# Layer 3 nucleus mask: tie handling shared with ScalarE, the turned-U buffer moved, and an earlier start for the second mask pass

A Trainium2 kernel in raw Bass, reviewed for correctness before it was run.

## The reference

~~~python
import numpy as np
import jax
import jax.numpy as jnp
def _softmax(x, axis=-1):
    return jax.nn.softmax(x, axis=axis)
def _gelu(x):
    return jax.nn.gelu(x, approximate=True)
def _silu(x):
    return jax.nn.silu(x)
def _sigmoid(x):
    return jax.nn.sigmoid(x)
def _layernorm(x, axis=-1, eps=1e-05):
    m = jnp.mean(x, axis=axis, keepdims=True)
    v = jnp.var(x, axis=axis, keepdims=True)
    return (x - m) / jnp.sqrt(v + eps)
def _scatter_add(tgt, idx, src, axis=0):
    return tgt.at[idx].add(src)
def _segment_sum(src, seg, n):
    return jax.ops.segment_sum(src, seg, n)
kernel_name = 'mk_adj_preln_d4_adj_r2_af1c97'
def setup_inputs(seed: int=0):
    np.random.seed(seed)
    _w = jnp.asarray
    def _rec_inputs():
        import jax
        import jax.numpy as jnp
        _gk = jax.random.key(seed)
        x = 7.22e-05 + 1 * jax.random.normal(jax.random.fold_in(_gk, 1), (1354, 256), jnp.float32)
        _w = (1.0 + jnp.arange(1354, dtype=jnp.float32)) ** (-0.5)
        _w = _w / _w.mean()
        _pij = jnp.clip(0.00295421 * _w[:, None] * _w[None, :], 0.0, 1.0)
        _a = jax.random.uniform(jax.random.fold_in(_gk, 2), (1354, 1354)) < _pij
        _a = jnp.logical_or(_a, jnp.eye(1354, dtype=bool))
        _af = _a.astype(jnp.float32)
        _af = _af * jax.random.uniform(jax.random.fold_in(_gk, 3), (1354, 1354), jnp.float32, 0.05, 1)
        adj = _af
        return (x, adj)
    x, adj = _rec_inputs()
    def _L0_gnn_setup():
        import jax, jax.numpy as jnp
        import numpy as np
        N = 8192
        IN_F = 256
        OUT_F = 256
        key = jax.random.key(seed)
        k1, k2, k3, k4, k5 = jax.random.split(key, 5)
        stdv = 1.0 / np.sqrt(OUT_F)
        inp = {'input': jax.random.normal(k1, (N, IN_F), dtype=jnp.float32), 'adj': jax.random.uniform(k2, (N, N), dtype=jnp.float32), 'weight': jax.random.uniform(k3, (IN_F, OUT_F), dtype=jnp.float32, minval=-stdv, maxval=stdv), 'learnable_diag_1': 0.01 * jax.random.normal(k4, (IN_F,), dtype=jnp.float32), 'bias': jax.random.uniform(k5, (OUT_F,), dtype=jnp.float32, minval=-stdv, maxval=stdv)}
        return inp
    _L0_gnn_all = _L0_gnn_setup()
    _L0_gnn_in = {k: v for k, v in _L0_gnn_all.items() if k in ('weight', 'learnable_diag_1', 'bias')}
    del _L0_gnn_all
    def _L1_gnn_setup():
        import jax, jax.numpy as jnp
        import numpy as np
        N = 3072
        D_IN = 256
        D_OUT = 256
        DENSITY = 0.005
        key = jax.random.key(seed)
        ks = jax.random.split(key, 12)
        x = jax.random.normal(ks[0], (N, D_IN), dtype=jnp.float32)
        adj_a = (jax.random.uniform(ks[1], (N, N)) < DENSITY).astype(jnp.float32)
        adj_b = (jax.random.uniform(ks[2], (N, N)) < DENSITY).astype(jnp.float32)
        W_sa = jax.random.normal(ks[3], (D_IN, D_OUT), dtype=jnp.float32) * (1.414 / np.sqrt(D_IN + D_OUT))
        a_sa = jax.random.normal(ks[4], (1, 2 * D_OUT), dtype=jnp.float32) * (1.414 / np.sqrt(1 + 2 * D_OUT))
        stdv = 1.0 / np.sqrt(D_OUT)
        W_gcnb = jax.random.uniform(ks[5], (D_IN, D_OUT), minval=-stdv, maxval=stdv, dtype=jnp.float32)
        b_gcnb = jax.random.uniform(ks[6], (D_OUT,), minval=-stdv, maxval=stdv, dtype=jnp.float32)
        s = 1.0 / np.sqrt(2 * D_IN)
        Wa = jax.random.uniform(ks[7], (1, 2 * D_IN), minval=-s, maxval=s, dtype=jnp.float32)
        ba = jax.random.uniform(ks[8], (1,), minval=-s, maxval=s, dtype=jnp.float32)
        Wb = jax.random.uniform(ks[9], (1, 2 * D_IN), minval=-s, maxval=s, dtype=jnp.float32)
        bb = jax.random.uniform(ks[10], (1,), minval=-s, maxval=s, dtype=jnp.float32)
        return {'x': x, 'adj_a': adj_a, 'adj_b': adj_b, 'W_sa': W_sa, 'a_sa': a_sa, 'W_gcnb': W_gcnb, 'b_gcnb': b_gcnb, 'Wa': Wa, 'ba': ba, 'Wb': Wb, 'bb': bb}
    _L1_gnn_all = _L1_gnn_setup()
    _L1_gnn_in = {k: v for k, v in _L1_gnn_all.items() if k in ('W_sa', 'a_sa', 'W_gcnb', 'b_gcnb', 'Wa', 'ba', 'Wb', 'bb')}
    del _L1_gnn_all
    def _L2_gnn_setup():
        import jax, jax.numpy as jnp
        import numpy as np
        N = 4096
        D = 256
        L = 2
        NEG_SLOPE = 0.01
        def _gat_layer(x, W, adj):
            proj = x @ W
            Wh, Ws = jnp.split(proj, 2, axis=-1)
            scores = Wh @ Ws.T
            a = jax.nn.softmax(scores, axis=-1) * adj
            out = a @ Wh
            out = out + x
            return jax.nn.leaky_relu(out, NEG_SLOPE)
        key = jax.random.key(seed)
        k1, k2, k3 = jax.random.split(key, 3)
        inputs = jax.random.normal(k1, (N, D), dtype=jnp.float32)
        adj = jax.random.randint(k2, (N, N), 0, 2).astype(jnp.float32)
        W_stack = jax.random.normal(k3, (L, D, 2 * D), dtype=jnp.float32) * (1.0 / np.sqrt(D))
        return {'inputs': inputs, 'adj': adj, 'W_stack': W_stack}
    _L2_gnn_all = _L2_gnn_setup()
    _L2_gnn_in = {k: v for k, v in _L2_gnn_all.items() if k in ('W_stack',)}
    del _L2_gnn_all
    def _L3_gnn_setup():
        import jax, jax.numpy as jnp
        import numpy as np
        N, D_IN, D_ATTN, STEPS, P_NUC, TAU = (2048, 256, 64, 2, 0.9, 1.0)
        LN_EPS = 1e-05
        def _xavier(key, shape):
            fan_in, fan_out = (shape[-2], shape[-1])
            lim = np.sqrt(6.0 / (fan_in + fan_out))
            return jax.random.uniform(key, shape, jnp.float32, -lim, lim)
        def _adj_from_feats(Xa, W1, W2, W3):
            Q = Xa @ W1
            K = Xa @ W3
            logits = Q @ W2 @ K.T / TAU
            idx = jnp.argsort(-logits, axis=1)
            vals = jnp.take_along_axis(logits, idx, axis=1)
            csum = jnp.cumsum(jax.nn.softmax(vals, axis=1), axis=1)
            k_i = jnp.sum(csum < P_NUC, axis=1) + 1
            ranks = jnp.arange(logits.shape[1])[None, :]
            keep_sorted = ranks < k_i[:, None]
            inv = jnp.argsort(idx, axis=1)
            keep = jnp.take_along_axis(keep_sorted, inv, axis=1)
            masked = jnp.where(keep, logits, -jnp.inf)
            return jax.nn.softmax(masked, axis=1)
        key = jax.random.key(seed)
        ks = jax.random.split(key, 9)
        return {'X': jax.random.normal(ks[0], (N, D_IN), jnp.float32), 'S': jax.random.uniform(ks[1], (N, N), jnp.float32), 'W1': _xavier(ks[2], (D_IN, D_ATTN)), 'W2': _xavier(ks[3], (D_ATTN, D_ATTN)), 'W3': _xavier(ks[4], (D_IN, D_ATTN)), 'U1': _xavier(ks[5], (STEPS, D_IN, D_IN)), 'U2': _xavier(ks[6], (STEPS, D_IN, D_IN)), 'U3': _xavier(ks[7], (STEPS, D_IN, D_IN)), 'gamma': jnp.ones((D_IN,), jnp.float32), 'beta': jnp.zeros((D_IN,), jnp.float32)}
    _L3_gnn_all = _L3_gnn_setup()
    _L3_gnn_in = {k: v for k, v in _L3_gnn_all.items() if k in ('W1', 'W2', 'W3', 'U1', 'U2', 'U3', 'gamma', 'beta')}
    del _L3_gnn_all
    return {'x': x, 'adj': adj, 'L0_gnn_weight': _L0_gnn_in['weight'], 'L0_gnn_learnable_diag_1': _L0_gnn_in['learnable_diag_1'], 'L0_gnn_bias': _L0_gnn_in['bias'], 'L1_gnn_W_sa': _L1_gnn_in['W_sa'], 'L1_gnn_a_sa': _L1_gnn_in['a_sa'], 'L1_gnn_W_gcnb': _L1_gnn_in['W_gcnb'], 'L1_gnn_b_gcnb': _L1_gnn_in['b_gcnb'], 'L1_gnn_Wa': _L1_gnn_in['Wa'], 'L1_gnn_ba': _L1_gnn_in['ba'], 'L1_gnn_Wb': _L1_gnn_in['Wb'], 'L1_gnn_bb': _L1_gnn_in['bb'], 'L2_gnn_W_stack': _L2_gnn_in['W_stack'], 'L3_gnn_W1': _L3_gnn_in['W1'], 'L3_gnn_W2': _L3_gnn_in['W2'], 'L3_gnn_W3': _L3_gnn_in['W3'], 'L3_gnn_U1': _L3_gnn_in['U1'], 'L3_gnn_U2': _L3_gnn_in['U2'], 'L3_gnn_U3': _L3_gnn_in['U3'], 'L3_gnn_gamma': _L3_gnn_in['gamma'], 'L3_gnn_beta': _L3_gnn_in['beta']}
def reference(x, adj, L0_gnn_weight, L0_gnn_learnable_diag_1, L0_gnn_bias, L1_gnn_W_sa, L1_gnn_a_sa, L1_gnn_W_gcnb, L1_gnn_b_gcnb, L1_gnn_Wa, L1_gnn_ba, L1_gnn_Wb, L1_gnn_bb, L2_gnn_W_stack, L3_gnn_W1, L3_gnn_W2, L3_gnn_W3, L3_gnn_U1, L3_gnn_U2, L3_gnn_U3, L3_gnn_gamma, L3_gnn_beta):
    import jax
    import jax.numpy as jnp
    def _L0_gnn_ref(input, adj, weight, learnable_diag_1, bias):
        import jax, jax.numpy as jnp
        import numpy as np
        N = 8192
        IN_F = 256
        OUT_F = 256
        e1 = jnp.matmul(adj, input)
        e2 = e1 * (learnable_diag_1 + 1.0)
        return jnp.matmul(input - e2, weight) + bias
    def _L1_gnn_ref(x, adj_a, adj_b, W_sa, a_sa, W_gcnb, b_gcnb, Wa, ba, Wb, bb):
        import jax, jax.numpy as jnp
        import numpy as np
        N = 3072
        D_IN = 256
        D_OUT = 256
        DENSITY = 0.005
        type_sum_a = adj_a @ x
        type_sum_b = adj_b @ x
        attn_a = jax.nn.sigmoid(jnp.concatenate([type_sum_a, x], axis=1) @ Wa.T + ba)
        attn_b = jax.nn.sigmoid(jnp.concatenate([type_sum_b, x], axis=1) @ Wb.T + bb)
        h = x @ W_sa
        Hd = h.shape[1]
        s_left = h @ a_sa[0, :Hd]
        s_right = h @ a_sa[0, Hd:]
        scores = s_left[:, None] + s_right[None, :]
        e = jnp.where(adj_a != 0, jnp.exp(-jax.nn.leaky_relu(scores, 0.01)), 0.0)
        attn = e / (jnp.sum(e, axis=1, keepdims=True) + 1e-05)
        x_a = attn @ h
        x_b = adj_b @ (x @ W_gcnb) + b_gcnb
        return jax.nn.sigmoid(attn_a * x_a + attn_b * x_b)
    def _L2_gnn_ref(inputs, adj, W_stack):
        import jax, jax.numpy as jnp
        import numpy as np
        N = 4096
        D = 256
        L = 2
        NEG_SLOPE = 0.01
        def _gat_layer(x, W, adj):
            proj = x @ W
            Wh, Ws = jnp.split(proj, 2, axis=-1)
            scores = Wh @ Ws.T
            a = jax.nn.softmax(scores, axis=-1) * adj
            out = a @ Wh
            out = out + x
            return jax.nn.leaky_relu(out, NEG_SLOPE)
        x = inputs
        for l in range(W_stack.shape[0]):
            x = _gat_layer(x, W_stack[l], adj)
        return x
    def _L3_gnn_ref(X, S, W1, W2, W3, U1, U2, U3, gamma, beta):
        import jax, jax.numpy as jnp
        import numpy as np
        N, D_IN, D_ATTN, STEPS, P_NUC, TAU = (2048, 256, 64, 2, 0.9, 1.0)
        LN_EPS = 1e-05
        def _xavier(key, shape):
            fan_in, fan_out = (shape[-2], shape[-1])
            lim = np.sqrt(6.0 / (fan_in + fan_out))
            return jax.random.uniform(key, shape, jnp.float32, -lim, lim)
        def _adj_from_feats(Xa, W1, W2, W3):
            Q = Xa @ W1
            K = Xa @ W3
            logits = Q @ W2 @ K.T / TAU
            idx = jnp.argsort(-logits, axis=1)
            vals = jnp.take_along_axis(logits, idx, axis=1)
            csum = jnp.cumsum(jax.nn.softmax(vals, axis=1), axis=1)
            k_i = jnp.sum(csum < P_NUC, axis=1) + 1
            ranks = jnp.arange(logits.shape[1])[None, :]
            keep_sorted = ranks < k_i[:, None]
            inv = jnp.argsort(idx, axis=1)
            keep = jnp.take_along_axis(keep_sorted, inv, axis=1)
            masked = jnp.where(keep, logits, -jnp.inf)
            return jax.nn.softmax(masked, axis=1)
        n = X.shape[0]
        S = S + jnp.eye(n, dtype=X.dtype)
        Rf = S / jnp.clip(S.sum(axis=1, keepdims=True), 1e-12)
        Rb = S / jnp.clip(S.sum(axis=0), 1e-12)[:, None]
        Xf, Xb, Xa = (X, X, X)
        Z = jnp.zeros_like(X)
        for s in range(STEPS):
            A = _adj_from_feats(Xa, W1, W2, W3)
            Xf = Rf @ Xf
            Xb = Rb @ Xb
            Xa = A @ Xa
            Z = Z + (Xf @ U1[s] + Xb @ U2[s] + Xa @ U3[s])
        Y = X + Z
        mu = Y.mean(axis=-1, keepdims=True)
        var = Y.var(axis=-1, keepdims=True)
        return (Y - mu) / jnp.sqrt(var + LN_EPS) * gamma + beta
    h = jnp.maximum(_layernorm(x, axis=-1), 0.0)
    x = x + _L0_gnn_ref(h, adj, L0_gnn_weight, L0_gnn_learnable_diag_1, L0_gnn_bias)
    h = jnp.maximum(_layernorm(x, axis=-1), 0.0)
    x = x + _L1_gnn_ref(h, adj, adj, L1_gnn_W_sa, L1_gnn_a_sa, L1_gnn_W_gcnb, L1_gnn_b_gcnb, L1_gnn_Wa, L1_gnn_ba, L1_gnn_Wb, L1_gnn_bb)
    h = jnp.maximum(_layernorm(x, axis=-1), 0.0)
    x = x + _L2_gnn_ref(h, adj, L2_gnn_W_stack)
    h = jnp.maximum(_layernorm(x, axis=-1), 0.0)
    x = x + _L3_gnn_ref(h, adj, L3_gnn_W1, L3_gnn_W2, L3_gnn_W3, L3_gnn_U1, L3_gnn_U2, L3_gnn_U3, L3_gnn_gamma, L3_gnn_beta)
    return x
_drawn_inputs = setup_inputs
def setup_inputs(seed=0):
    import zlib
    import numpy as np
    out = dict(_drawn_inputs(seed))
    spreads = {'L3_gnn_gamma': (1.0, 0.2), 'L3_gnn_beta': (0.0, 0.1)}
    factors = {'L0_gnn_learnable_diag_1': 5.644,
     'L1_gnn_a_sa': 4.005,
     'L1_gnn_b_gcnb': 7.942,
     'L1_gnn_Wa': 3.981,
     'L2_gnn_W_stack': 4.307}
    for name, (base, spread) in spreads.items():
        noise = np.random.default_rng([zlib.crc32(name.encode()), seed]).standard_normal(out[name].shape)
        drawn = base * np.exp(spread * noise) if base else spread * noise
        out[name] = jnp.asarray(drawn.astype(out[name].dtype))
    for name, factor in factors.items():
        out[name] = (out[name] * factor).astype(out[name].dtype)
    return out
~~~

## The kernel before

This version passed the check below.

Parts that the change does not touch are left out, as marked.

~~~python
from contextlib import ExitStack
import concourse.bass as bass
from concourse import mybir
F32 = mybir.dt.float32
F32R = mybir.dt.float32r
U32 = mybir.dt.uint32
ALU = mybir.AluOpType
ACT = mybir.ActivationFunctionType
AX = mybir.AxisListType
P = 128
N = 1354
NT = -(-N // P)
NP = NT * P
D = 256
KB = D // P
BANK = 512
CHUNKS = [(c, min(BANK, N - c)) for c in range(0, N, BANK)]
LN_EPS = 1e-5
SLOPE = 0.01
P_NUC = 0.9
RT = 4
PIECES = [(0, 4), (4, 8), (8, NT)]
BASE_BITS = 0x38000000
TOP_BIT = 26
SEARCH_BITS = 27
COARSE_BITS = {"A0": 5, "A1": 8}
ACT_TILES = 4
T_BANKS = 5
T_FIRST = 2
DVE_TILES = NT - ACT_TILES
PJ = {name: NT * k for k, name in enumerate(["L0", "L1", "L2a", "L2b", "L3q", "L3a"])}
GA = {name: NT * k for k, name in enumerate(["L0", "L1b", "L1a", "L2a", "L2b", "A0", "A1"])}
STR = {name: NT * k for k, name in enumerate(["L2a", "L2b", "A0", "A1"])}
GAL1A = [GA["L1b"] + 2 * t + 2 for t in range(NT)]
GAL1B = [GA["L1b"] + 2 * t + 1 for t in range(NT)]
SCO = {name: NT * k for k, name in enumerate(["L2a", "L2b", "A0", "A1"])}
MSK = {name: NT * k for k, name in enumerate(["L1a", "L2a", "L2b"])}
KEEP = {name: NT * k for k, name in enumerate(["A0", "A1"])}
WPREP = {name: k + 1 for k, name in enumerate(["L0", "L1", "L1r", "L2a", "L2b", "L3q", "L3a"])}
NORM = {name: k + 1 for k, name in enumerate(["L0", "L1", "L2", "L3", "end"])}
def wait(eng, sem, value):
    if isinstance(value, int) and value <= 0:
        return
    eng.wait_ge(sem, value)
def pipeline(eng, *steps, peel=3, first=0, ring=2):
    def turn(t, place, static):
        for lag, step in steps:
# ... lines 48 to 52 left out
    if peel < NT:
        assert (NT - peel) % ring == 0
        with eng.Fori(peel, NT - ring + 1, ring) as t:
            for k in range(ring):
                turn(t + k, (peel + k) % ring, False)
# ... lines 58 to 64 left out
def each_tile(eng, step):
    with eng.Fori(0, NT, 1) as t:
        step(t)
def build(nc, x, adjT, w0, d0, b0, w_sa, a_sa, w_gc, b_gc, wa, ba, wb, bb, w_l2, w1, w2, w3, u1, u2, u3, gamma,
          beta, out):
    with ExitStack() as ctx:
        def sb(name, shape, dt=F32, at=ctx):
            return at.enter_context(nc.sbuf_tensor(name, shape, dt))
        def sem(name):
            return ctx.enter_context(nc.semaphore(name))
        X = sb("x_rows", [P, NT, D])
        H = sb("h_rows", [P, NT, D])
        Y = sb("y_rows", [P, NT, D])
        with ExitStack() as whole:
            F1 = sb("feat1", [P, NT, D + 3], F32, whole)
            F2 = sb("feat2", [P, NT, D + 1], F32, whole)
        with ExitStack() as whole:
            FG = sb("feat_fb", [P, NT, 2 * D], F32, whole)
        FH = sb("feat_hi", [P, NT, D + 2], F32R)
        FL = sb("feat_lo", [P, NT, D + 2], F32R)
        sb("feat_rest", [P, 16])
        with ExitStack() as whole:
            L1S = sb("e_strip", [P, 2, NP], F32, whole)
            ADJ = sb("adj_strip", [P, 2, NT, P], F32, whole)
        with ExitStack() as whole:
            UT = sb("u_turned_fb", [P, 2, 4 * KB, P], F32, whole)
        SH = sb("strip_hi_buf", [P, 2, NT, P], F32R)
        SL = sb("strip_lo_buf", [P, 2, NT, P], F32R)
        TMP = sb("tmp", [P, NP])
        with ExitStack() as whole:
            UW = sb("u_weights", [P, KB, 4 * D], F32, whole)
        WH = sb("w_hi_buf", [P, KB, 520], F32R)
        WL = sb("w_lo_buf", [P, KB, 520], F32R)
        W12 = sb("w12", [P, KB, 64])
        ident = sb("ident", [P, P])
        onezero = sb("onezero", [P, NT, 2])
        ticks = sb("ticks", [P, 48])
        bcast = sb("bcast", [P, D])
        stats = sb("stats", [P, NT, 6])
        mv = sb("mean_var", [P, NT, 2])
        var = sb("var_eps", [P, NT])
        std = sb("std", [P, NT])
        rstd = sb("rstd", [P, NT])
        nmr = sb("neg_mean_rstd", [P, NT])
        small = sb("small", [P, 33, NT])
        nmax, zsum, rz, rowsum, rrow, colsum, rcol = (small[:, k, :] for k in range(7))
        cut, mass, bits, cand, keep, zkept, rkept, target = (small[:, 7 + k, :] for k in range(8))
        den, rden, ra = (small[:, 15 + k, :] for k in range(3))
        nudged, relu_sum, sign_sum, upper, below, above, strict, ties, qlim, short, over, acc, open_, tied, bad = (
            small[:, 18 + k, :] for k in range(15))
        top8 = sb("top8", [P, 2, NT, 8])
        run9 = sb("run9", [P, 2, NT, 9])
        same_tile = sb("same_tile", [P, NT, 9])
        flags = sb("flags", [P, 3])
        real = sb("real_row", [P, 1])
        flag_i = sb("flag_int", [1, 3], U32)
        vab = sb("vab", [P, NT, 3])
        tab = sb("tab", [P, NT, 2])
        bab = sb("bab", [P, 2])
        d1 = sb("d1", [P, KB])
        hT_H = SH[:, 0, 0:KB * RT, :].rearrange("p (k r) i -> p k r i", k=KB)
        hT_L = SL[:, 0, 0:KB * RT, :].rearrange("p (k r) i -> p k r i", k=KB)
# ... lines 127 to 131 left out
        with ExitStack() as scope:
            AT = sb("adj_t", [P, NT, NP], F32, scope)
            with ExitStack() as s1:
                SLB = sb("s_left", [P, NP], F32, s1)
# ... lines 136 to 142 left out
            with ExitStack() as s2:
                TH = sb("whs_t_hi", [P, 4, NP], F32R, s2)
                TL = sb("whs_t_lo", [P, 4, NP], F32R, s2)
                QH = sb("q_hi", [P, 2, KB, P], F32R, s2)
                QL = sb("q_lo", [P, 2, KB, P], F32R, s2)
                vrow = sb("vrow", [P, D], F32, s2)
        with ExitStack() as scope:
            E = sb("e_rows", [P, NT, N], F32, scope)
            with ExitStack() as s4:
                TQH = sb("qk_t_hi", [P, 2, NP], F32R, s4)
                TQL = sb("qk_t_lo", [P, 2, NP], F32R, s4)
            with ExitStack() as s5:
                EQ = sb("is_tie", [P, NT, N], mybir.dt.uint8, s5)
                UR = sb("u_rows_fb", [P, 2, 2 * D], F32, s5)
            sb("qk_hold", [P, 4 * NP], F32, scope)
            AQH = sb("aq_hi", [P, 2, P], F32R, scope)
            AQL = sb("aq_lo", [P, 2, P], F32R, scope)
            VQH = sb("wqk_hi", [P, KB, D], F32R, scope)
            VQL = sb("wqk_lo", [P, KB, D], F32R, scope)
            UA = sb("u_rows_a", [P, NT, D], F32, scope)
            ET2 = sb("kept_tile", [P, NP], F32, scope)
            gam = sb("gamma_bcast", [P, D], F32, scope)
            bet = sb("beta_bcast", [P, D], F32, scope)
        tie_row = [L1S[:, b, 0:N] for b in range(2)]
        kept_t = [TMP[:, :], ET2[:, :]]
        SC = ctx.enter_context(nc.psum_tensor("scores", [P, 3 * BANK], F32))
        TP = ctx.enter_context(nc.psum_tensor("turned_ps", [P, 3 * BANK], F32))
        OUT = [ctx.enter_context(nc.psum_tensor(f"out{b}", [P, BANK], F32)) for b in range(2)]
        pbank = [[SC[:, 0:BANK], SC[:, BANK:2 * BANK], SC[:, 2 * BANK:]],
                 [OUT[0][:, :], OUT[1][:, :], TP[:, 2 * BANK:]]]
        TPS = TP[:, 0:NP].rearrange("p (j i) -> p j i", j=NT)
        turned_a = [ps[:, 0:NP].rearrange("p (j i) -> p j i", j=NT) for ps in (SC, TP)]
# ... lines 175 to 190 left out
        q_staged, scored, maxed, exped = (sem(n) for n in ("q_staged", "scored", "maxed", "exped"))
        strip_turned, masked, kept = sem("strip_turned"), sem("masked"), sem("kept")
        z_summed, scored_z, e_raw = sem("z_summed"), sem("lrelu_made"), sem("e_raw")
        gate_in, gate_out = sem("gate_in"), sem("gate_out")
        sig_out, x_l1 = sem("sig_out"), sem("x_l1")
        ld_u, ld_strip = sem("ld_u"), [sem(f"ld_strip_{b}") for b in range(2)]
        s_gathered, s_scaled, y_from_h = sem("s_gathered"), sem("s_scaled"), sem("y_from_h")
        t_gathered, t_scaled, t_turned, t_copied, t_product, t_done, flag_read = (sem(n) for n in (
            "t_gathered", "t_scaled", "t_turned", "t_copied", "t_product", "t_done", "flag_read"))
        cand_ready, act_step = sem("cand_ready"), sem("act_step")
        flag_ready, flag_sum = sem("flag_ready"), sem("flag_sum")
        general = {name: sem(f"general_{name}") for name in KEEP}
        tie_step = {name: sem(f"tie_step_{name}") for name in KEEP}
        second_look = {name: sem(f"second_look_{name}") for name in KEEP}
        pads = sem("pads")
        col_sums = sem("col_sums")
        dve_done = sem("dve_done")
        fin, x_beta = sem("final_rows"), sem("x_plus_beta")
        dve_mid, dve_tail, dve_seq = (sem(n) for n in ("dve_mid", "dve_tail", "dve_seq"))
        fin_a = sem("final_scaled")
        block = ctx.enter_context(nc.Block())
        def w_rows(w):
            return w.rearrange("(k p) n -> p k n", p=P)
        def jrows(tile):
            return tile[:, 0:NP].rearrange("p (j i) -> p j i", j=NT)
        def turned_bank(b):
            return TP[:, BANK * b:BANK * b + D].rearrange("p (k i) -> p k i", k=KB)
        def turned_width(t, r):
            if r % 2:
                return t * P - P, 2 * P
            if isinstance(t, int) and t == NT - 1:
                return t * P, P
            return None, 0
        def turned_products(t, r, banks):
            c, n = turned_width(t, r)
            return [(c, n, pbank[r // 2][1 + k][:, 0:2 * n].rearrange("p (k i) -> p k i", k=2),
                     slice(2 * k, 2 * k + 2)) for k in range(banks if n else 0)]
        def s_half(t):
            bank = pbank[0][t // 2] if t < 6 else TP[:, (t // 2 - 3) * BANK:(t // 2 - 2) * BANK]
            return bank[:, (t % 2) * D:(t % 2 + 1) * D]
        def t_bank(t):
# ... lines 232 to 237 left out
        def _(sp):
# ... lines 239 to 285 left out
            adj_strips(lambda t: [(s_gathered, NT - 1 + t)], range(T_FIRST), lambda t: NT + t)
            sp.wait_ge(strip_turned, SCO["A0"] + NT)
            sp.dma_start(raw[:, :, 0:D], w_rows(u3[0])).then_inc(ld_w, 16)
            sp.dma_start(raw[:, :, D:2 * D], w_rows(u3[1])).then_inc(ld_w, 16)
# ... lines 290 to 299 left out
        LD = {}
# ... lines 301 to 341 left out
        def _(act):
# ... lines 343 to 349 left out
            def stage_norm(p0):
                def step(t, r):
                    wait(act, turned, p0 + t - 3)
                    act.activation(rows_in[:, r:r + 1, :], X[:, bass.ds(t, 1), :], ACT.Relu,
                                   bias=nmr[:, bass.ds(t, 1)], scale=rstd[:, bass.ds(t, 1)]).then_inc(staged, 1)
                return step
            def stage_copy(p0, src):
                def step(t, r):
                    wait(act, turned, p0 + t - 3)
                    act.activation(rows_in[:, r:r + 1, :], src[:, bass.ds(t, 1), :], ACT.Copy).then_inc(staged, 1)
                return step
            def turn(p0):
# ... lines 362 to 377 left out
            def turned_part(dst, banks):
# ... lines 379 to 382 left out
                return part
            def copy_part(dst, bank, c0, n, scale=None):
                def part(t, r):
                    b = r % 2
# ... lines 387 to 397 left out
            def exp_l2(s0):
                def step(t, b):
                    wait(act, maxed, s0 + t + 1)
                    wait(act, strip_turned, s0 + t - 1)
                    act.activation(expt[b][:, 0:N], SC[:, 0:N], ACT.Exp, bias=nmax[:, bass.ds(t, 1)],
                                   accum_out=zsum[:, bass.ds(t, 1)]).then_inc(exped, 1)
                return step
            split_w("L0", WH[:, :, 0:2 * D], raw[:, :, 0:2 * D])
# ... lines 406 to 430 left out
            def exp_l1(t):
                act.wait_ge(scored_z, t + 1)
                act.activation(l1_strip[t % 3], l1_strip[t % 3], ACT.Exp, scale=-1.0).then_inc(e_raw, 1)
            def gate_l1(t):
                act.wait_ge(gate_in, t + 1)
                act.activation(tab[:, t, :], tab[:, t, :], ACT.Exp, scale=-1.0).then_inc(gate_out, 1)
            z_l1(0)
            for t in range(NT):
# ... lines 439 to 450 left out
            def norm_h(t, r=0):
                act.activation(H[:, bass.ds(t, 1), :], X[:, bass.ds(t, 1), :], ACT.Relu, bias=nmr[:, bass.ds(t, 1)],
                               scale=rstd[:, bass.ds(t, 1)]).then_inc(h_rows, 1)
            for name in ("L2a", "L2b"):
                if name == "L2b":
# ... lines 456 to 471 left out
            project_rows(
                PJ["L3q"], stage_norm(PJ["L3q"]), lambda t, r: act.activation(relu_sum[:, bass.ds(t, 1)], var[:, bass.ds(t, 1)], ACT.Copy),
                turned_part(lambda c, n: TQH[:, :, bass.ds(c, n)], 1), before=[(1, norm_h)])
            def exp_a(s0):
                def step(t, b):
                    wait(act, maxed, s0 + t + 1)
                    act.activation(E[:, bass.ds(t, 1), :], [SC, TP][b][:, 0:N], ACT.Exp, bias=nmax[:, bass.ds(t, 1)],
                                   accum_out=zsum[:, bass.ds(t, 1)]).then_inc(exped, 1)
                return step
            def coarse(name):
                out2 = UA[:, :, :].rearrange("p t d -> p (t d)")
                before = COARSE_BITS["A0"] if name == "A1" else 0
                with act.Fori(0, COARSE_BITS[name], 1) as i:
                    act.wait_ge(cand_ready, i + (before + 1))
                    for k in range(2 * ACT_TILES):
                        t = DVE_TILES + k // 2
                        if k >= 2:
                            act.wait_ge(act_step, i * (2 * ACT_TILES) + (before * 2 * ACT_TILES + k - 1))
                        act.activation(out2[:, (k % 2) * N:(k % 2 + 1) * N], E[:, t, :],
                                       [ACT.Relu, ACT.Sign][k % 2], bias=nudged[:, t:t + 1],
                                       accum_out=[relu_sum, sign_sum][k % 2][:, t:t + 1]).then_inc(act_step, 1)
            def strip_of_turned(name):
                def step(t, b):
                    wait(act, strip_turned, SCO[name] + t + 1)
                    wait(act, gathered, GA[name] + t - 1)
                    act.activation(ADJ[:, b, :, :], turned_a[b], ACT.Copy).then_inc(strip_hi, 1)
                return step
            def scale_s(t):
                act.wait_ge(s_gathered, min(t + 2 - t % 2, NT))
                act.activation(FG[:, t, 0:D], s_half(t), ACT.Copy, scale=rrow[:, t:t + 1])
                act.activation(FG[:, t, D:2 * D], s_half(t), ACT.Copy, scale=rcol[:, t:t + 1]).then_inc(s_scaled, 1)
            def scale_t(t):
                act.wait_ge(t_gathered, t + 1)
                if t >= 2:
                    act.wait_ge(t_turned, t - 1)
                act.activation(UR[:, t % 2, 0:D], t_bank(t)[:, 0:D], ACT.Copy, scale=rrow[:, t:t + 1])
                act.activation(UR[:, t % 2, D:2 * D], t_bank(t)[:, D:2 * D], ACT.Copy,
                               scale=rcol[:, t:t + 1]).then_inc(t_scaled, 1)
            def copy_t(t):
                act.wait_ge(t_turned, t + 1)
                if t >= 2:
                    act.wait_ge(t_product, t - 1)
                for b in range(2):
                    ins = act.activation(UT[:, t % 2, 2 * KB * b:2 * KB * (b + 1), :],
                                         OUT[b][:, :].rearrange("p (k i) -> p k i", k=2 * KB), ACT.Copy)
                ins.then_inc(t_copied, 1)
            def out_t(t):
                act.wait_ge(t_product, t + 1)
                act.activation(Y[:, t, :], t_z, ACT.Copy).then_inc(t_done, 1)
            def finish_t(t0, t1):
                scale_t(t0)
                for t in range(t0, t1):
                    if t + 1 < t1:
                        scale_t(t + 1)
                    copy_t(t)
                    out_t(t)
            pipeline(act, (0, exp_a(SCO["A0"])))
            coarse("A0")
            for t in range(NT):
                scale_s(t)
            finish_t(0, T_FIRST)
            act.wait_ge(projected, PJ["L3q"] + NT)
            pipeline(act, (0, strip_of_turned("A0")))
            split_w("L3a", WH[:, :, 0:2 * D], raw[:, :, 0:2 * D])
            act.wait_ge(gather_read, GA["A0"] + NT)
            act.wait_ge(w_lo, WPREP["L3a"])
            project_rows(
                PJ["L3a"], stage_copy(PJ["L3a"], UA), copy_part(lambda t: H[:, bass.ds(t, 1), :], 0, D, D),
                turned_part(lambda c, n: TQH[:, :, bass.ds(c, n)], 1))
            pipeline(act, (0, exp_a(SCO["A1"])))
            coarse("A1")
            finish_t(T_FIRST, NT)
            act.wait_ge(projected, PJ["L3a"] + NT)
            pipeline(act, (0, strip_of_turned("A1")))
            act.wait_ge(var_ready, NORM["end"])
            act.activation(std[:, :], var[:, :], ACT.Sqrt).then_inc(std_ready, 1)
            act.wait_ge(norm_ready, NORM["end"])
            def last(t):
                act.activation(Y[:, bass.ds(t, 1), :], Y[:, bass.ds(t, 1), :], ACT.Identity,
                               bias=nmr[:, bass.ds(t, 1)], scale=rstd[:, bass.ds(t, 1)]).then_inc(fin_a, 1)
            each_tile(act, last)
        @block.tensor
        def _(pe):
            def turn(p0):
                def step(t, r):
                    b = r % 2
# ... lines 558 to 653 left out
            def turn_l2(s0, m0):
                def step(t, b):
                    wait(pe, exped, s0 + t + 1)
                    wait(pe, masked, m0 + t)
                    for j in range(NT):
                        ins = pe.transpose(TP[:, j * P:(j + 1) * P], expt[b][:, j * P:(j + 1) * P], ident[:, :])
                    ins.then_inc(strip_turned, 1)
                return step
            def scores_a(s0):
# ... lines 663 to 671 left out
            def turn_a(name):
                def step(t, b):
                    wait(pe, kept, KEEP[name] + t + 1)
                    wait(pe, strip_hi, STR[name] + t - 1)
                    for j in range(NT):
                        ins = pe.transpose(turned_a[b][:, j, :], kept_t[b][:, j * P:(j + 1) * P], ident[:, :])
                    ins.then_inc(strip_turned, 1)
                return step
            one = (0, FH, FL, D)
# ... lines 681 to 721 left out
            for name in ("L2a", "L2b"):
# ... lines 723 to 726 left out
                if name != "L2a":
                    pe.wait_ge(exped, SCO[name])
                project_rows(PJ[name], proj_l2(PJ[name]))
                pe.wait_ge(proj_read, PJ[name] + NT)
# ... lines 731 to 752 left out
            def project_t(t):
                pe.wait_ge(t_copied, t + 1)
                if t >= 1:
                    pe.wait_ge(t_done, t)
                for c in range(4):
                    for k in range(KB):
                        pe.matmul(t_z, UT[:, t % 2, KB * c + k, :], UW[:, k, c * D:(c + 1) * D],
                                  start=(c == 0 and k == 0), stop=False)
                pe.matmul(t_z, ident[:, :], Y[:, t, :], start=False, stop=True).then_inc(t_product, 1)
            def raised(name, k):
                pe.wait_ge(flag_ready, 2 * (name == "A1") + k + 1)
                pe.matmul(flag_out[:, k:k + 1], onezero[:, 0, 0:1], flags[:, k:k + 1], start=True,
                          stop=True).then_inc(flag_sum, 1)
                pe.wait_ge(flag_read, 2 * (name == "A1") + k + 1)
            def proj_l3a(t, r):
                blocks_read(PJ["L3a"], t, r)
# ... lines 769 to 776 left out
            for name, pj in (("A0", "L3q"), ("A1", "L3a")):
                pe.wait_ge(proj_read, PJ[pj] + NT)
                pe.wait_ge(proj_hi, PJ[pj] + NT)
                pipeline(pe, (0, scores_a(SCO[name])))
                pe.wait_ge(exped, SCO[name] + NT)
                if name == "A0":
                    pe.wait_ge(h_rows, 2 * NT)
                    for t in range(NT):
                        gather_s(t)
                    pe.wait_ge(s_scaled, NT)
                    for t in range(T_FIRST):
                        gather_t(t)
                    pe.wait_ge(ld_u, 16 * 4)
                    pe.wait_ge(y_from_h, 1)
                    for t in range(T_FIRST):
                        turn_t(t)
                    for t in range(T_FIRST):
                        project_t(t)
                    pe.wait_ge(t_done, T_FIRST)
                    raised(name, 0)
                    raised(name, 1)
                else:
                    pe.wait_ge(ld_u, 16 * 8)
                    for t in range(T_FIRST, T_FIRST + T_BANKS):
                        gather_t(t)
                    turn_t(T_FIRST)
                    for t in range(T_FIRST, NT):
                        if t + T_BANKS < NT:
                            gather_t(t + T_BANKS)
                        if t + 1 < NT:
                            turn_t(t + 1)
                        project_t(t)
                        if t == T_FIRST + 1:
                            pe.wait_ge(t_done, t + 1)
                            raised(name, 0)
                    pe.wait_ge(t_done, NT)
                    raised(name, 1)
                pipeline(pe, (0, turn_a(name)), (1, gather_whole(name)))
                if name == "A0":
                    pe.wait_ge(w_lo, WPREP["L3a"])
                    pe.wait_ge(gather_read, GA["A0"] + NT)
                    project_rows(PJ["L3a"], proj_l3a)
        @block.vector
        def _(dve):
            seq = [0]
            def then(ins):
                seq[0] += 1
                ins.then_inc(dve_seq, 1)
                dve.wait_ge(dve_seq, seq[0])
# ... lines 826 to 833 left out
            def stat(t, src):
                return dve.bn_stats(stats[:, bass.ds(t, 1), :], src[:, bass.ds(t, 1), :])
            def norm_stats(name):
                for t in range(NT):
                    ins = dve.bn_aggr(mv[:, t, :], stats[:, t, :])
                then(ins)
                dve.tensor_scalar(var[:, :], mv[:, :, 1], LN_EPS, None, ALU.add).then_inc(var_ready, 1)
                dve.wait_ge(std_ready, NORM[name])
                then(dve.reciprocal(rstd[:, :], std[:, :]))
# ... lines 843 to 917 left out
            def sum_column(t, b):
                dve.tensor_reduce(one(colsum, t), AT[:, bass.ds(t, 1), :], AX.X, ALU.add).then_inc(col_sums, 1)
            dve.wait_ge(ld_adj, 16 * NT)
            pipeline(dve, (0, sum_column), (0, read(GA["L0"], read_l0)))
# ... lines 922 to 956 left out
            def read_l1a(t):
                dve.wait_ge(gate_out, t + 1)
                dve.tensor_scalar(tab[:, t, :], tab[:, t, :], 1.0, None, ALU.add).then_inc(dve_tail, 1)
                dve.wait_ge(gathered, GAL1A[t])
                link_t(t, 2, dve.tensor_scalar(den[:, t:t + 1], OUT[1][:, D:D + 1], 1e-5, None, ALU.add))
# ... lines 962 to 997 left out
            for name in ("L2a", "L2b"):
# ... lines 999 to 1009 left out
                def top(t, b):
                    wait(dve, scored, SCO[name] + t + 1)
                    dve.tensor_reduce(one(nmax, t), SC[:, 0:N], AX.X, ALU.max, negate=True).then_inc(maxed, 1)
                def mask(t, b):
                    wait(dve, strip_turned, SCO[name] + t + 1)
                    wait(dve, strip_hi, STR[name] + t)
                    wait(dve, strip_lo, STR[name] + t)
# ... lines 1017 to 1022 left out
                def read_l2(t, b):
                    wait(dve, exped, SCO[name] + t + 1)
                    link2(t, 1, dve.reciprocal(one(rz, t), one(zsum, t)))
                    link2(t, 2, dve.scalar_tensor_tensor(out=vrow[:, :], in0=OUT[b][:, 0:D], scalar=one(rz, t),
# ... lines 1027 to 1047 left out
            for name in ("A0", "A1"):
                def top_a(t, b):
                    wait(dve, scored, SCO[name] + t + 1)
                    dve.tensor_reduce(one(nmax, t), [SC, TP][b][:, 0:N], AX.X, ALU.max, negate=True).then_inc(maxed, 1)
                pipeline(dve, (0, top_a))
                dve.wait_ge(exped, SCO[name] + NT)
                n = int(name == "A1")
                dve.tensor_scalar(target, zsum, P_NUC, None, ALU.mult)
# ... lines 1056 to 1058 left out
                def search(s, turns, base, own):
# ... lines 1060 to 1063 left out
                    def search_turn(i):
# ... lines 1065 to 1085 left out
                        if own < NT:
                            dve.wait_ge(act_step, i * (2 * ACT_TILES) + ((n * COARSE_BITS["A0"] + 1) * 2 * ACT_TILES))
                            reached(counted(dve.scalar_tensor_tensor(
                                out=acc[:, own:], in0=sign_sum[:, own:], scalar=float(N), in1=nudged[:, own:],
# ... lines 1090 to 1115 left out
                def look_below(s, base):
                    def below_upper(t):
                        if t >= 2:
                            dve.wait_ge(s, base + 2 * t - 1)
                        dve.scalar_tensor_tensor(out=kept_t[t % 2][:, 0:N], in0=E[:, t, :], scalar=upper[:, t:t + 1],
                                                 in1=E[:, t, :], op0=ALU.is_lt, op1=ALU.mult,
                                                 accum_out=below[:, t:t + 1]).then_inc(s, 1)
                    below_upper(0)
                    for t in range(NT):
                        if t + 1 < NT:
                            below_upper(t + 1)
                        dve.wait_ge(s, base + max(2 * t, 1))
                        dve.max(t8[:, t, :], kept_t[t % 2][:, 0:N]).then_inc(s, 1)
                    done = [base + 2 * NT]
                    dve.wait_ge(s, done[0])
# ... lines 1131 to 1136 left out
                    next_step(dve.tensor_tensor(m8, sum9[:, :, 0:8], wide(target, 8), ALU.is_ge))
                    dve.tensor_reduce(over, m8, AX.X, ALU.add).then_inc(s, 1)
                    next_step(dve.scalar_tensor_tensor(out=y8, in0=m8, scalar=4.0, in1=t8, op0=ALU.mult, op1=ALU.add),
                              2)
                    next_step(dve.tensor_reduce(acc, y8, AX.X, ALU.min))
                    next_step(dve.tensor_tensor(upper, upper, acc, ALU.min))
                    next_step(dve.tensor_tensor(m8, t8, wide(upper, 8), ALU.is_ge))
                    dve.tensor_reduce(acc, m8, AX.X, ALU.add).then_inc(s, 1)
                    next_step(dve.tensor_tensor(short, m8[:, :, 7], over, ALU.add), 2)
                    next_step(dve.tensor_tensor(acc, acc, short, ALU.add))
# ... lines 1147 to 1149 left out
                def mass_above(s, base, dst):
                    dve.tensor_tensor(m8, t8, wide(upper, 8), ALU.is_gt).then_inc(s, 1)
                    dve.wait_ge(s, base + 1)
                    dve.tensor_tensor(m8, m8, t8, ALU.mult).then_inc(s, 1)
# ... lines 1154 to 1172 left out
                def settle_ties():
# ... lines 1174 to 1186 left out
                    for t in range(NT):
                        dve.tensor_scalar(EQ[:, t, :], E[:, t, :], upper[:, t:t + 1], 0.0, ALU.is_equal, ALU.add,
                                          accum_out=ties[:, t:t + 1]).then_inc(m, 1)
                    dve.wait_ge(m, m4 + NT)
                    m5 = m4 + NT
# ... lines 1192 to 1202 left out
                    with dve.If(any_bad >= 1):
                        g = general[name]
                        b1 = search(g, SEARCH_BITS, 0, NT)
                        for t in range(NT):
                            if t >= 2:
                                dve.wait_ge(g, b1 + t - 1)
                            dve.scalar_tensor_tensor(out=kept_t[t % 2][:, 0:N], in0=E[:, t, :], scalar=cut[:, t:t + 1],
                                                     in1=E[:, t, :], op0=ALU.is_gt, op1=ALU.mult,
                                                     accum_out=strict[:, t:t + 1]).then_inc(g, 1)
                        for t in range(NT):
                            dve.tensor_scalar(EQ[:, t, :], E[:, t, :], cut[:, t:t + 1], None,
                                              ALU.is_equal).then_inc(g, 1)
                        dve.tensor_copy(upper, cut).then_inc(g, 1)
                        dve.memset(tied, 1.0).then_inc(g, 1)
                        dve.wait_ge(g, b1 + 2 * NT + 2)
                    s = tie_step[name]
                    dve.reciprocal(acc, upper).then_inc(s, 1)
                    dve.tensor_tensor(qlim, target, strict, ALU.subtract).then_inc(s, 1)
                    dve.tensor_scalar(tied, tied, -2.0 * N, 2.0 * N + 1.0, ALU.mult, ALU.add).then_inc(s, 1)
                    dve.wait_ge(s, 3)
                    dve.tensor_tensor(qlim, qlim, acc, ALU.mult).then_inc(s, 1)
                    dve.wait_ge(s, 4)
                    dve.tensor_tensor(qlim, qlim, tied, ALU.add).then_inc(s, 1)
                    dve.wait_ge(s, 5)
                def drop_ties(t):
                    s = tie_step[name]
                    dve.tensor_tensor_scan(tie_row[0], EQ[:, t, :], EQ[:, t, :], 0.0, ALU.add,
                                           ALU.max).then_inc(s, 1)
                    dve.wait_ge(s, 5 + 3 * t + 1)
                    dve.scalar_tensor_tensor(out=tie_row[1], in0=tie_row[0], scalar=qlim[:, t:t + 1],
                                             in1=EQ[:, t, :], op0=ALU.is_ge, op1=ALU.mult).then_inc(s, 1)
                    dve.wait_ge(s, 5 + 3 * t + 2)
                    dve.scalar_tensor_tensor(out=E[:, t, :], in0=tie_row[1], scalar=-2.0, in1=E[:, t, :],
                                             op0=ALU.mult, op1=ALU.add).then_inc(s, 1)
                    dve.wait_ge(s, 5 + 3 * t + 3)
                def keep_e(t, b):
                    wait(dve, strip_turned, SCO[name] + t - 1)
                    dve.scalar_tensor_tensor(out=kept_t[b][:, 0:N], in0=E[:, bass.ds(t, 1), :], scalar=one(upper, t),
                                             in1=E[:, bass.ds(t, 1), :], op0=ALU.is_ge, op1=ALU.mult,
                                             accum_out=one(zkept, t)).then_inc(kept, 1)
                link_a = chain(dve_tail, 1)
                link_y = chain(dve_mid, 1) if name == "A1" else None
                def read_a(t, b):
                    wait(dve, kept, KEEP[name] + t + 1)
                    link_a(t, 1, dve.reciprocal(one(rkept, t), one(zkept, t)))
                    if name == "A0":
                        return dve.tensor_scalar(row(UA, t), OUT[b][:, 0:D], one(rkept, t), None, ALU.mult)
                    link_y(t, 1, dve.scalar_tensor_tensor(out=row(Y, t), in0=OUT[b][:, 0:D], scalar=one(rkept, t),
                                                          in1=row(Y, t), op0=ALU.mult, op1=ALU.add))
                    return stat(t, Y)
                def keep_untied(t, b):
                    drop_ties(t)
                    keep_e(t, b)
                with dve.If(unsettled < 1):
                    mark(flag_ready)
                    mark(flag_read)
                    dve.wait_ge(t_done, T_FIRST if name == "A0" else NT)
                    pipeline(dve, (0, keep_e), (2, read(GA[name], read_a)), peel=NT)
                with dve.If(unsettled >= 1):
                    settle_ties()
                    dve.wait_ge(t_done, T_FIRST if name == "A0" else NT)
                    pipeline(dve, (0, keep_untied), (2, read(GA[name], read_a)), peel=NT)
                dve.wait_ge(gather_read, GA[name] + NT)
                if name == "A0":
                    dve.wait_ge(y_from_h, 1)
                    dve.wait_ge(ld_w, LD["L3a"])
                    mark(raw_ready)
                    split_w("L3a", WL[:, :, 0:2 * D], raw[:, :, 0:2 * D], WH[:, :, 0:2 * D])
                    def evac_l3a(t, r):
                        b = r % 2
                        lo_of_turned(t, r, TQL, TQH, 1)
                        return dve.tensor_tensor(row(Y, t), row(Y, t), pbank[b][0][:, 0:D], ALU.add)
                    project_rows(PJ["L3a"], evac_l3a)
# ... lines 1276 to 1284 left out
_ORDER = ["x", "adjT", "L0_gnn_weight", "L0_gnn_learnable_diag_1", "L0_gnn_bias", "L1_gnn_W_sa", "L1_gnn_a_sa",
          "L1_gnn_W_gcnb", "L1_gnn_b_gcnb", "L1_gnn_Wa", "L1_gnn_ba", "L1_gnn_Wb", "L1_gnn_bb", "L2_gnn_W_stack",
          "L3_gnn_W1", "L3_gnn_W2", "L3_gnn_W3", "L3_gnn_U1", "L3_gnn_U2", "L3_gnn_U3", "L3_gnn_gamma", "L3_gnn_beta"]
def kernel(**inputs):
    import numpy as _np
    import concourse.bacc as _bacc
    from concourse import mybir as _mybir
    from concourse.bass_utils import run_bass_kernel_spmd as _run
# ... lines 1293 to 1300 left out
    for name in _ORDER:
        a = _np.ascontiguousarray(inputs[name])
        arrays[f"in_{name}"] = a
        args.append(nc.dram_tensor(f"in_{name}", a.shape, _mybir.dt.from_np(a.dtype), kind="ExternalInput").ap())
    args.append(nc.dram_tensor("out_rows", (N, D), _mybir.dt.float32, kind="ExternalOutput").ap())
# ... lines 1306 to 1309 left out
~~~

## The change

The tie path used to take three VectorE passes per tile before the keep pass. Now ScalarE forms `LIFT * (E - upper)` for each row, VectorE adds 1 where the running tie count is below `qlim`, and the keep pass tests the sum against 1.0, so `E` is no longer rewritten. `UT` moves from the strip buffers, where it overlapped `tie_row`, to the space of `UA`. Together with an earlier second flag product and a later `t_done` wait, this lets the A1 keep pass start while the forward/backward products are still finishing.

~~~diff
--- before.py
+++ after.py
@@ -25,8 +25,9 @@
 SEARCH_BITS = 27
 COARSE_BITS = {"A0": 5, "A1": 8}
 ACT_TILES = 4
 T_BANKS = 5
+LIFT = 2.0 ** 60
 T_FIRST = 2
 DVE_TILES = NT - ACT_TILES
 PJ = {name: NT * k for k, name in enumerate(["L0", "L1", "L2a", "L2b", "L3q", "L3a"])}
 GA = {name: NT * k for k, name in enumerate(["L0", "L1b", "L1a", "L2a", "L2b", "A0", "A1"])}
@@ -85,10 +86,8 @@
         sb("feat_rest", [P, 16])
         with ExitStack() as whole:
             L1S = sb("e_strip", [P, 2, NP], F32, whole)
             ADJ = sb("adj_strip", [P, 2, NT, P], F32, whole)
-        with ExitStack() as whole:
-            UT = sb("u_turned_fb", [P, 2, 4 * KB, P], F32, whole)
         SH = sb("strip_hi_buf", [P, 2, NT, P], F32R)
         SL = sb("strip_lo_buf", [P, 2, NT, P], F32R)
         TMP = sb("tmp", [P, NP])
         with ExitStack() as whole:
@@ -105,14 +104,14 @@
         var = sb("var_eps", [P, NT])
         std = sb("std", [P, NT])
         rstd = sb("rstd", [P, NT])
         nmr = sb("neg_mean_rstd", [P, NT])
-        small = sb("small", [P, 33, NT])
+        small = sb("small", [P, 34, NT])
         nmax, zsum, rz, rowsum, rrow, colsum, rcol = (small[:, k, :] for k in range(7))
         cut, mass, bits, cand, keep, zkept, rkept, target = (small[:, 7 + k, :] for k in range(8))
         den, rden, ra = (small[:, 15 + k, :] for k in range(3))
-        nudged, relu_sum, sign_sum, upper, below, above, strict, ties, qlim, short, over, acc, open_, tied, bad = (
-            small[:, 18 + k, :] for k in range(15))
+        nudged, relu_sum, sign_sum, upper, below, above, strict, ties, qlim, short, over, acc, open_, tied, bad, lifted = (
+            small[:, 18 + k, :] for k in range(16))
         top8 = sb("top8", [P, 2, NT, 8])
         run9 = sb("run9", [P, 2, NT, 9])
         same_tile = sb("same_tile", [P, NT, 9])
         flags = sb("flags", [P, 3])
@@ -158,8 +157,10 @@
             AQH = sb("aq_hi", [P, 2, P], F32R, scope)
             AQL = sb("aq_lo", [P, 2, P], F32R, scope)
             VQH = sb("wqk_hi", [P, KB, D], F32R, scope)
             VQL = sb("wqk_lo", [P, KB, D], F32R, scope)
+            with ExitStack() as s6:
+                UT = sb("u_turned_fb", [P, 2, 4 * KB, P], F32, s6)
             UA = sb("u_rows_a", [P, NT, D], F32, scope)
             ET2 = sb("kept_tile", [P, NP], F32, scope)
             gam = sb("gamma_bcast", [P, D], F32, scope)
             bet = sb("beta_bcast", [P, D], F32, scope)
@@ -201,8 +202,9 @@
         flag_ready, flag_sum = sem("flag_ready"), sem("flag_sum")
         general = {name: sem(f"general_{name}") for name in KEEP}
         tie_step = {name: sem(f"tie_step_{name}") for name in KEEP}
         second_look = {name: sem(f"second_look_{name}") for name in KEEP}
+        limit_ready, row_diff = sem("limit_ready"), sem("row_diff")
         pads = sem("pads")
         col_sums = sem("col_sums")
         dve_done = sem("dve_done")
         fin, x_beta = sem("final_rows"), sem("x_plus_beta")
@@ -495,8 +497,15 @@
                     wait(act, strip_turned, SCO[name] + t + 1)
                     wait(act, gathered, GA[name] + t - 1)
                     act.activation(ADJ[:, b, :, :], turned_a[b], ACT.Copy).then_inc(strip_hi, 1)
                 return step
+            def diff_row(name):
+                def step(t, b):
+                    wait(act, kept, KEEP[name] + t)
+                    wait(act, row_diff, KEEP[name] + t)
+                    act.activation(tie_row[1], E[:, bass.ds(t, 1), :], ACT.Identity, bias=lifted[:, bass.ds(t, 1)],
+                                   scale=LIFT).then_inc(row_diff, 1)
+                return step
             def scale_s(t):
                 act.wait_ge(s_gathered, min(t + 2 - t % 2, NT))
                 act.activation(FG[:, t, 0:D], s_half(t), ACT.Copy, scale=rrow[:, t:t + 1])
                 act.activation(FG[:, t, D:2 * D], s_half(t), ACT.Copy, scale=rcol[:, t:t + 1]).then_inc(s_scaled, 1)
@@ -530,9 +539,10 @@
             for t in range(NT):
                 scale_s(t)
             finish_t(0, T_FIRST)
             act.wait_ge(projected, PJ["L3q"] + NT)
-            pipeline(act, (0, strip_of_turned("A0")))
+            act.wait_ge(limit_ready, 1)
+            pipeline(act, (0, diff_row("A0")), (1, strip_of_turned("A0")))
             split_w("L3a", WH[:, :, 0:2 * D], raw[:, :, 0:2 * D])
             act.wait_ge(gather_read, GA["A0"] + NT)
             act.wait_ge(w_lo, WPREP["L3a"])
             project_rows(
@@ -541,9 +551,10 @@
             pipeline(act, (0, exp_a(SCO["A1"])))
             coarse("A1")
             finish_t(T_FIRST, NT)
             act.wait_ge(projected, PJ["L3a"] + NT)
-            pipeline(act, (0, strip_of_turned("A1")))
+            act.wait_ge(limit_ready, 2)
+            pipeline(act, (0, diff_row("A1")), (1, strip_of_turned("A1")))
             act.wait_ge(var_ready, NORM["end"])
             act.activation(std[:, :], var[:, :], ACT.Sqrt).then_inc(std_ready, 1)
             act.wait_ge(norm_ready, NORM["end"])
             def last(t):
@@ -808,10 +819,12 @@
                         project_t(t)
                         if t == T_FIRST + 1:
                             pe.wait_ge(t_done, t + 1)
                             raised(name, 0)
+                        if t == NT - 3:
+                            pe.wait_ge(t_done, t + 1)
+                            raised(name, 1)
                     pe.wait_ge(t_done, NT)
-                    raised(name, 1)
                 pipeline(pe, (0, turn_a(name)), (1, gather_whole(name)))
                 if name == "A0":
                     pe.wait_ge(w_lo, WPREP["L3a"])
                     pe.wait_ge(gather_read, GA["A0"] + NT)
@@ -1227,15 +1240,13 @@
                 def drop_ties(t):
                     s = tie_step[name]
                     dve.tensor_tensor_scan(tie_row[0], EQ[:, t, :], EQ[:, t, :], 0.0, ALU.add,
                                            ALU.max).then_inc(s, 1)
-                    dve.wait_ge(s, 5 + 3 * t + 1)
+                    dve.wait_ge(s, 5 + 2 * t + 1)
+                    dve.wait_ge(row_diff, KEEP[name] + t + 1)
                     dve.scalar_tensor_tensor(out=tie_row[1], in0=tie_row[0], scalar=qlim[:, t:t + 1],
-                                             in1=EQ[:, t, :], op0=ALU.is_ge, op1=ALU.mult).then_inc(s, 1)
-                    dve.wait_ge(s, 5 + 3 * t + 2)
-                    dve.scalar_tensor_tensor(out=E[:, t, :], in0=tie_row[1], scalar=-2.0, in1=E[:, t, :],
-                                             op0=ALU.mult, op1=ALU.add).then_inc(s, 1)
-                    dve.wait_ge(s, 5 + 3 * t + 3)
+                                             in1=tie_row[1], op0=ALU.is_lt, op1=ALU.add).then_inc(s, 1)
+                    dve.wait_ge(s, 5 + 2 * t + 2)
                 def keep_e(t, b):
                     wait(dve, strip_turned, SCO[name] + t - 1)
                     dve.scalar_tensor_tensor(out=kept_t[b][:, 0:N], in0=E[:, bass.ds(t, 1), :], scalar=one(upper, t),
                                              in1=E[:, bass.ds(t, 1), :], op0=ALU.is_ge, op1=ALU.mult,
@@ -1246,22 +1257,29 @@
                     wait(dve, kept, KEEP[name] + t + 1)
                     link_a(t, 1, dve.reciprocal(one(rkept, t), one(zkept, t)))
                     if name == "A0":
                         return dve.tensor_scalar(row(UA, t), OUT[b][:, 0:D], one(rkept, t), None, ALU.mult)
+                    dve.wait_ge(t_done, NT)
                     link_y(t, 1, dve.scalar_tensor_tensor(out=row(Y, t), in0=OUT[b][:, 0:D], scalar=one(rkept, t),
                                                           in1=row(Y, t), op0=ALU.mult, op1=ALU.add))
                     return stat(t, Y)
                 def keep_untied(t, b):
                     drop_ties(t)
-                    keep_e(t, b)
+                    wait(dve, strip_turned, SCO[name] + t - 1)
+                    dve.scalar_tensor_tensor(out=kept_t[b][:, 0:N], in0=tie_row[1], scalar=1.0, in1=E[:, t, :],
+                                             op0=ALU.is_ge, op1=ALU.mult, accum_out=one(zkept, t)).then_inc(kept, 1)
+                def set_limit():
+                    dve.tensor_scalar(lifted, upper, -LIFT, None, ALU.mult).then_inc(limit_ready, 1)
                 with dve.If(unsettled < 1):
+                    set_limit()
                     mark(flag_ready)
                     mark(flag_read)
-                    dve.wait_ge(t_done, T_FIRST if name == "A0" else NT)
+                    dve.wait_ge(t_done, T_FIRST)
                     pipeline(dve, (0, keep_e), (2, read(GA[name], read_a)), peel=NT)
                 with dve.If(unsettled >= 1):
                     settle_ties()
-                    dve.wait_ge(t_done, T_FIRST if name == "A0" else NT)
+                    set_limit()
+                    dve.wait_ge(t_done, T_FIRST)
                     pipeline(dve, (0, keep_untied), (2, read(GA[name], read_a)), peel=NT)
                 dve.wait_ge(gather_read, GA[name] + NT)
                 if name == "A0":
                     dve.wait_ge(y_from_h, 1)
~~~

## The check

The check is the build for the chip, then a run in the instruction-level simulator with its race detector on. The run must end, and the outputs must be finite and agree with the reference within bounds. The ways it can end:

A. it passes
B. a data race: two accesses to the same memory (SBUF, PSUM or DRAM) that nothing orders, a PSUM bank conflict among them
C. a semaphore race: a wait that different increments can meet, or an increment or clear that is not ordered with a wait and can change what the wait sees
D. deadlock or hang: instructions wait on each other for ever, whether the build finds the cycle, the simulator stops, or the run times out
E. NaN or inf turns up in an output or on the way
F. wrong values: finite, but they differ from the reference by more than the check allows
G. a read of memory that was never written or still holds another tile's data, or an access out of bounds
H. the build refuses the kernel: no space, an operand or instruction that the hardware rules do not allow, or a check of the builder such as low-precision accumulation
I. the chip stops the program with an error

## The review, before the run

**`UT` over `UA`.** `UT` takes 2·8·128·4 = 8192 bytes and `UA` 11264, so the overlay fits.
- ScalarE's `coarse` uses `UA` as scratch before `copy_t` writes `UT`. `scale_t` follows `coarse` on ScalarE, PE turns the scaled rows, and `copy_t` waits on `t_turned`, which closes the loop.
- In A0, `read_a` writes `UA` only after `dve.wait_ge(t_done, T_FIRST)`. Each `t_done` follows `t_product`, so `project_t(0)` and `project_t(1)` have read `UT`.
- In A1, `read_a` writes `Y`, not `UA`. The `stage_copy` reads of `UA` precede `coarse("A1")`, and the `maxed` waits of `exp_a` in between follow PE's use of the staged rows.

**`tie_row` (the `SH` bytes).**
- Row 1 is written by `diff_row(t)` after `kept >= KEEP+t`, so keep(t-1) has read it. The `row_diff` wait orders successive ScalarE writes.
- VectorE waits `row_diff >= KEEP+t+1` before adding in place, then `5 + 2 * t + 2` before the keep pass.
- The scan of t+1 overwrites row 0 only after that same wait.
- In A1 the scan may now run before `t_done` reaches NT, but `UT` has left those bytes. VectorE has already evacuated L3a, so PE has finished with `hT_H`.
- In A0, ScalarE first waits for `projected` of L3q. Later L3a staging waits for `gather_read`.

**Counts.**
- `tie_step` has 5 setup increments and then 2 per tile; the waits 5+2t+1 and 5+2t+2 match.
- `limit_ready` rises once per name, because the two `If` bodies exclude each other; ScalarE waits for 1, then 2.
- `row_diff` reaches 11, then 22. The settled branch ignores it, but ScalarE still runs every `diff_row`, so the A1 base of 11 holds.

**Deadlock.**
- ScalarE runs d0, d1, s0, d2, s1 and so on, where d is `diff_row` and s is `strip_of_turned`. d(t+1) needs keep(t). That needs d(t) and turn_a(t-2), both already reachable.
- read(t-2) needs gather(t-2), which needs s(t-2) and turn_a(t-1), and neither needs keep(t+1).
- In A1, PE stops at t = 8 for `raised(name, 1)`. VectorE raises that flag in `settle_ties`, or by `mark`, before any wait on `row_diff`. PE then finishes and ScalarE reaches `diff_row`.

**Flag product at t = 8.** `pe.wait_ge(t_done, t + 1)` means `t_z` of tile 8 has been read. `raised` holds PE until `flag_read`. This is the discipline already used at t = 3.

**`Y`, `E`, `lifted` and `kept_t`.**
- The A1 update of `Y` keeps `dve.wait_ge(t_done, NT)`, now inside `read_a`.
- `E` is only read after `exp_a`. ScalarE's read is ordered by `limit_ready`, which follows `exped`.
- A1's write of `lifted` comes after `exped` of A1, so after A0's last `diff_row`.
- `look_below` already uses `TMP` and `ET2` in this window, so the earlier keep pass opens no new conflict there.

**Numerics.**
- Scaling by 2^60 is exact. The Trainium skill's ScalarE page gives the affine as one fused multiply-add, so a tie yields exactly 0.
- The search base 0x38000000 is 2^-15, so a value above the cut differs by at least 2^-38. Lifted, that is 2^22, well above 1.
- A value below the cut lifts to about -2^21 or lower, and adding 1 cannot rescue it.
- Ties become 1 or 0 by `is_lt`, the exact complement of the old `is_ge` drop. Magnitudes stay near 2^60, with no overflow.

**Space and shapes.** `small` grows by 44 bytes per partition. My sum for the adjacency scope with `s2` is about 212,000 of about 212,800 bytes. The `s1` scope is only partly shown. A `[P,1,N]` input with a `[P,N]` output on ScalarE mirrors `exp_a` reversed.

**Least trust.** The `UA`/`UT` overlay deserves the least, since the elided search and `settle_ties` lines could use `UA` as VectorE scratch during `finish_t`. The visible scratch is `kept_t` and `EQ`.

Chances: A 86%, B 5%, C 1%, D 2%, E 1%, F 2%, G 1%, H 2%, I 0%.
Forecast: A

## The result

The version passed the check. It also gave the right result on a Trainium2 chip.

## Which parts matter

Each of these was run through the same check:

- the change without its part at lines 812 to 1237 (from `pe.wait_ge(t_done, NT)`) of the kernel before: failed with a data race ("RaceCondition: Single-core race (core 0) / WRITE(e_strip) without proper synchronization with prior op WRITE(e_strip) which is Activation instruction #696, but this WRITE is only synchronized with Activation instructions through #695. / Prior Instruction I-1687 : ACT Activation wait:S[row_diff]>=11 out=[dt.float32@e_strip_set+1408:[[2816, 128], [1, 1354]]] in=[dt.float32@e_rows_set:[[14894, 128], [1, 1354]], dt.float32@small_set+363:[[374, 128], [1, 1]], 1152921504606847000, 0] func=ActivationFunctionType.Identity  update:S[row_diff]++1")
- the change without its part at lines 1250 to 1263 (from `link_y(t, 1, dve.scalar_tensor_tensor(out=row(Y, t), in0=OUT[b][:, 0:D`) of the kernel before: deadlocked ("DeadlockException: Deadlock detected! / simulate(): machine quiescent with 6 timeline(s) still parked — deadlock: /   core 0 I-125: parked on SemWait { wait: SyncWait { sync_type: semaphore, id: 136, ant_name: Some("strip_turned"), wait_mode: sem_ge_imm, wait_value: Some(33), wait_reg: None }, receive_overhead_ns: 0 }")

## Why

The version passes, and two runs with a part left out show which new orderings carry weight.

**The shared row `tie_row[1]`.** ScalarE's `diff_row` writes it. VectorE then adds to it in place, after `dve.wait_ge(row_diff, KEEP[name] + t + 1)`. The first left-out run restored the old `drop_ties`, which has no such wait, and put PE's second flag product back behind `t_done` at NT; the detector reported a race.
- The prior write waits for `row_diff` >= 11. KEEP["A1"] is 11, so it is `diff_row("A1")` at t = 0.
- Its output starts at `e_strip` + 1408 = NP, which is row 1.
- Its bias is at `small` + 363 = 33 * 11, the slot of `lifted`.

The only VectorE write of that row in the code shown is in `drop_ties`. A1 therefore appears to have taken the `unsettled >= 1` branch on the check's inputs. No race from A0 was reported first, which suggests A0 was settled; that is inference.

The opposite direction, ScalarE's next row against VectorE's read of this one, is held by `wait(act, kept, KEEP[name] + t)`. Leaving that out was not run.

**The start signal `limit_ready`.** In code order ScalarE meets `act.wait_ge(limit_ready, 1)` before the pipeline that holds both `diff_row` and `strip_of_turned`. `set_limit` gives the increment, once in each of two exclusive branches. The second left-out run dropped `set_limit` together with the new keep pass and the `t_done` changes, and it deadlocked.

This is a missing increment rather than a cycle.
- ScalarE stays at `limit_ready`, so `strip_hi` stays at 22, as the STR bases place it.
- `turn_a("A0")` needs 22 + t - 1, so t = 2 needs 23. At most two A0 strips turn, and `strip_turned` stops at 24 or less.
- The parked wait for 33 fits `sp.wait_ge(strip_turned, SCO["A0"] + NT)`, which is 22 + 11. The message does not name the engine, and five other parked timelines are not printed.

**`UT` and the earlier start.** `UT` used to lie over the first 8192 bytes of the strip buffer, and `tie_row[0]`, 1354 floats, fills the first 5416 bytes of the same space. Once VectorE waits only for `t_done` >= T_FIRST, the A1 scan of tile 0 could overwrite a `UT` that PE still reads. Moving `UT` onto `UA` removes that overlap. In A0 the wait for `T_FIRST` still separates `UT` from `read_a`'s write of `UA`. Keeping the old placement was not run.

In the tie branch only VectorE work before the first in-place add, such as the end of `settle_ties` and that scan, can start early. `diff_row("A1")` follows `finish_t(T_FIRST, NT)` on ScalarE, so the keep pass still waits for it.

**`Y` in A1.** `out_t` and `read_a` both write it. `dve.wait_ge(t_done, NT)` now stands inside `read_a`. PE also waits for `t_done` at NT before the pipeline with `gather_whole`, so the new wait may be partly redundant. Removing it alone was not run.

**Numerics.** A power-of-two product is exact, so a tie gives 0. The largest E is about 1, so zsum is at least about 1. At most 1354 values, none above the limit, must cover the last tenth, so the limit is at least about 0.1/1354 = 7.4e-5, above 2^-14. A neighbour then differs by at least 2^-38, which lifts to 2^22, and adding 0 or 1 cannot flip the test against 1.0. A `LIFT` near 2^30 would have left such differences below 1. That slip was not run.

**Not settled.** The runs do not show whether the `any_bad >= 1` search ran, nor whether any row held a real tie at its limit.

## On a chip

The version also gave the right result on a Trainium2 chip, which covers the paths its inputs took. A simulator pass alone leaves open how the real ScalarE rounds `Identity` at values near 2^60; the Trainium skill's ScalarE page lists identity with a 1 ULP budget, far too small to move a difference of 2^22 across 1. Nothing shown says whether the chip run reached the general search.

## The review in hindsight

The forecast was right. The deciding step was the one on `tie_row`: "VectorE waits `row_diff >= KEEP+t+1` before adding in place". The first left-out run raced on exactly that row. The count of `limit_ready`, "once per name, because the two `If` bodies exclude each other", named the increment whose absence deadlocked the second run.

Two points were weaker. The numerics leaned on the affine being one fused multiply-add, but multiplying by 2^60 is exact, so a tie gives 0 with or without fusion. The bound also took the search base 2^-15 as a floor, while `look_below` can lower `upper` after the search. The firmer floor comes from the mass itself, 0.1/1354.

The place named as least trusted, the `UA`/`UT` overlay, was not tested alone by any run. The pass shows it holds on the paths that the inputs took.

## What to carry to other kernels

When a helper engine takes over part of an in-place update, look for a wait in each direction on the shared row: consumer after producer, and the next producer after the last consumer. Dropping the part that held the consumer's wait gave a race here.
When a new start semaphore gates an engine, check that every exclusive branch increments it exactly once. Dropping the part that held the increments stopped the program, and the one parked wait printed was on another semaphore, so follow such a report back to the first missing increment.
